# A change to a kernel

A Trainium2 kernel in Tile. Each change is traced through the code before it is run; then its result is given, and at the end why.

## The inputs

From the reference program:

~~~python
kernel_name = 'mk_recurrent_d2_jaxref_r4_2f8faf'
~~~

The reference program's inputs, by name, type and shape:

~~~text
L0_attn_x: float32 [2, 2048, 256]
L0_attn_qkv_w: float32 [256, 768]
L0_attn_qkv_b: float32 [768]
L0_attn_rq_w: float32 [256, 64]
L0_attn_rq_b: float32 [64]
L0_attn_rkv_w: float32 [256, 128]
L0_attn_rkv_b: float32 [128]
L0_attn_rout_w: float32 [64, 256]
L0_attn_rout_b: float32 [256]
L0_attn_out_w: float32 [256, 256]
L0_attn_out_b: float32 [256]
L0_attn_gl_w: float32 [16, 1]
L0_attn_gr_w: float32 [16, 1]
L0_ffn_Wr: float32 [8, 256]
L0_ffn_W1: float32 [8, 256, 1024]
L0_ffn_b1: float32 [8, 1024]
L0_ffn_Wo: float32 [1024, 256]
L0_ffn_bo: float32 [256]
L0_ffn_gamma: float32 [256]
L0_ffn_beta: float32 [256]
L1_attn_ln1_g: float32 [256]
L1_attn_ln1_b: float32 [256]
L1_attn_w_qkv: float32 [256, 768]
L1_attn_b_qkv: float32 [768]
L1_attn_w_out: float32 [256, 256]
L1_attn_b_out: float32 [256]
L1_attn_ln2_g: float32 [256]
L1_attn_ln2_b: float32 [256]
L1_attn_w1: float32 [256, 1024]
L1_attn_b1: float32 [1024]
L1_attn_w2: float32 [1024, 256]
L1_attn_b2: float32 [256]
L1_ffn_wqkv: float32 [2, 256, 1536]
L1_ffn_q_scale: float32 [2, 64]
L1_ffn_k_scale: float32 [2, 64]
L1_ffn_wo: float32 [2, 512, 256]
L1_ffn_ln_g: float32 [2, 256]
L1_ffn_ln_b: float32 [2, 256]
L1_ffn_w1: float32 [2, 256, 1364]
L1_ffn_b1: float32 [2, 1364]
L1_ffn_w2: float32 [2, 682, 256]
L1_ffn_b2: float32 [2, 256]
~~~

## The kernel

This version passes the check below. Parts that the changes do not touch are left out, as marked.

~~~python
from contextlib import ExitStack
import concourse.bass as bass
import concourse.tile as tile
from concourse import mybir
from concourse._compat import with_exitstack
F32 = mybir.dt.float32
AF = mybir.ActivationFunctionType
ALU = mybir.AluOpType
AX = mybir.AxisListType
P = 128
B, S, D = 2, 2048, 256
NT = B * S // P
TPB = S // P
GT = 4
GW = GT * P
NG = NT // GT
GPB = NG // B
E, FF = 8, 1024
I32 = mybir.dt.int32
FT = NT + E - 1
# ... lines 21 to 25 left out
def kernel_body(ctx: ExitStack, tc: tile.TileContext, io: dict, col: dict):
# ... lines 27 to 29 left out
    def sb(pool, shape, tag, bufs=None):
# ... lines 31 to 51 left out
    ati = const.tile([P, NT], I32, name="ati", tag="ati")
# ... lines 53 to 64 left out
    def ln_rsqrt(rs, mv, eps):
        n = mv.shape[1]
        nc.gpsimd.tensor_scalar(rs, mv[:, :, 1], eps, 1.0, ALU.add, ALU.mult)
        nc.gpsimd.tensor_tensor(rs, rs, nhalf[:, 0:n], ALU.pow)
    def normalize(out, in_, mv, rs, i):
        nc.vector.tensor_scalar(out, in_, mv[:, i, 0:1], rs[:, i : i + 1], ALU.subtract, ALU.mult)
    def in_turn(*lanes):
        order = []
        for i, (a, b, lane) in enumerate(lanes):
            total, at = sum(w for w, _ in lane), 0.0
            for w, do in lane:
                order.append((a + (b - a) * (at + w / 2) / total, i, len(order), do))
                at += w
        for _, _, _, do in sorted(order, key=lambda x: x[:3]):
            do()
    def soften(pr, sc, mask, mn):
        nc.vector.tensor_tensor_reduce(pr, sc, mask, 1.0, CAP, ALU.add, ALU.min, mn)
    def weigh16(pool, q, kT, bi, nk, mask, zs, blk, more=None):
        banks = [bank("s") for _ in range(4)]
# ... lines 84 to 139 left out
    def sums():
        return [bank("acc").rearrange("p (b q) -> p b q", q=P) for _ in range(2)]
# ... lines 142 to 146 left out
    def divided(pool, aT, rz):
# ... lines 148 to 152 left out
        for e in range(2):
            h = slice(64 * e, 64 * e + 64)
            nc.vector.tensor_tensor(
# ... lines 156 to 158 left out
                ALU.mult,
            )
        return o
    def project_q(hT, w, q, bq, c):
        mm = bank("s")
# ... lines 164 to 166 left out
        be, bo = bq
        nc.scalar.activation(q[:, :, 0, :], m3, AF.Identity, bias=be[:, c : c + 1], scale=cc("even"))
        nc.vector.tensor_scalar(q[:, :, 1, :], m3, cc("odd"), bo[:, c : c + 1], ALU.mult, ALU.add)
    def project_k(hT, w, kT, bk, c):
        mm = bank("s")
# ... lines 172 to 180 left out
        mm = bank("s")[:, 0 : 2 * P].rearrange("p (b n) -> p b n", b=2)
# ... lines 182 to 194 left out
    def masked_biases(pool, name):
        be = sb(pool, [P, 2], "bqe", 1)
        bo = sb(pool, [P, 2], "bqo", 1)
        b = cols[:, col[name] : col[name] + 2]
        nc.vector.tensor_scalar(be, b, cc("even"), None, ALU.mult)
        nc.vector.tensor_scalar(bo, b, cc("odd"), None, ALU.mult)
# ... lines 201 to 209 left out
        mm = bank("s")[:, 0:D]
# ... lines 211 to 229 left out
    stream = sb(res, [P, NT * D], "stream")
    G = stream.rearrange("p (n d) -> p n d", d=D)
# ... lines 232 to 237 left out
    def rotation_rows(rw, row):
        w = row.rearrange("p (a h d) -> p a h d", a=2, h=2)
        nc.vector.tensor_copy(rw[:, 0:2, :, :], w)
        nc.vector.tensor_scalar(rw[:, 2:4, 0, :], w[:, :, 1, :], -1.0, None, ALU.mult)
# ... lines 242 to 250 left out
    def group(r):
        return slice((r % NG) * GT, (r % NG) * GT + GT)
# ... lines 253 to 258 left out
    def shift(pool, what, r, x, t0=0, nt=GT):
        xs, h = shifted_rows(pool, what, r), x[:, :, P:D]
        b = t0 + nt
        c = min(b, GT - 1)
        nc.sync.dma_start(xs[1:113, t0:b, :], h[0:112, t0:b, :])
        nc.sync.dma_start(xs[113:128, t0:b, :], h[112:127, t0:b, :])
        if t0 < c:
            nc.sync.dma_start(xs[0:1, t0 + 1 : c + 1, :], h[127:128, t0:c, :])
        if b == GT and r % GPB < GPB - 1:
            nc.sync.dma_start(shifted_rows(pool, what, r + 1)[0:1, 0, :], h[127:128, GT - 1, :])
    def gate_head(r):
        x = G[:, group(r), :]
        lane = []
        if r < NG:
# ... lines 273 to 285 left out
            def product(t):
                nc.gpsimd.tensor_tensor(d["sg"][:, t, :], d["sg"][:, t, :], d["yg"][:, t, :], ALU.mult)
# ... lines 288 to 323 left out
    def gate_branch(next_head):
        NR, NM = 2 * NG, 2 * NT
# ... lines 326 to 353 left out
        def weigh64(qT, kT, blk, nk):
            banks = [bank("s") for _ in range(2)]
# ... lines 356 to 394 left out
        x1s, tiles, scores, turns, accs, outs = {}, {}, {}, {}, {}, {}
# ... lines 396 to 414 left out
        def prepare(m):
            l, r, t = m // NT, m // GT, m % GT
            d = tiles[m] = {}
            def begin():
# ... lines 419 to 421 left out
                nc.gpsimd.tensor_tensor(tab, bc(b, 2, [P, 4, 2, 32]), rw[l], ALU.mult)
# ... lines 423 to 452 left out
            def cross(hf):
                if not hf:
                    d["r2"] = sb(pools["scr"], [P, 2, 8, DH], "scr", 5)
                nc.gpsimd.tensor_tensor(
# ... lines 457 to 459 left out
                    ALU.mult,
# ... lines 461 to 468 left out
            def straight():
                nc.vector.tensor_tensor(
# ... lines 471 to 473 left out
                    ALU.mult,
# ... lines 475 to 477 left out
            def scale():
                nc.vector.tensor_tensor(d["sq"], d["sq"], bc(d["inv"], 3, [P, 2, 8, DH]), ALU.mult)
# ... lines 480 to 499 left out
        def sum_block(i):
            n, blk = i // 2, i % 2
            if not blk:
                accs[n] = [
                    bank("acc")[:, 0 : 4 * (DH + 1)].rearrange("p (b u d) -> p b u d", b=2, u=2) for _ in range(2)
# ... lines 505 to 507 left out
        def divide(n):
# ... lines 509 to 514 left out
            for w in range(2):
                nc.vector.tensor_tensor(
                    o[:, :, :, w, :], acc[w][:, :, :, 0:DH], bc(rz[:, w, :, :], 3, [P, 2, 2, DH]), ALU.mult
# ... lines 518 to 534 left out
        def project_tile(n):
# ... lines 536 to 538 left out
            for c in range(4):
                nc.tensor.matmul(
                    mm[:, 0:D],
                    lhsT=oT[:, c // 2, c % 2, :, :].rearrange("p b q -> p (b q)"),
                    rhs=wo[n // NT][:, c, :],
# ... lines 544 to 548 left out
            nc.vector.tensor_tensor(x1s[r][:, t, :], mm[:, 0:D], G[:, n % NT, :], ALU.add)
            if n == NT - 1:
# ... lines 551 to 553 left out
        def finish(n):
            return [(0.5, lambda: divide(n)), (0.5, lambda: turn_out(n)), (1, lambda: project_tile(n))]
        def attention(r):
            lane = []
            for i in range(2 * GT * r, 2 * GT * (r + 1)):
                n, odd = i // 2 - 1, i % 2
                def small(i=i, odd=odd):
                    if i + 1 < 2 * NM:
                        score(i + 1)
                    sum_block(i)
                    if odd and i + 1 < 2 * NM:
                        divide(i // 2)
                lane += [(1, lambda i=i: turn_weights(i)), (1, lambda: None), (1.5, small)]
# ... lines 567 to 571 left out
        def forward(r, t0=0, nt=GT):
            d = {}
            l, g = r // NG, r % NG
            ts, w = range(t0, t0 + nt), nt * P
            def begin():
                d["x1"] = x1s[r]
                shift(pe, "xs_b", r, d["x1"], t0, nt)
                d["mv"] = sb(pe, [P, GT, 2], "f_mv", 2)
                d["rs"] = sb(pe, [P, GT], "f_rs", 2)
                d["h2"] = sb(pe, [P, GT, P], "h2", 1)
# ... lines 582 to 584 left out
            def norm(t):
                xs = shifted["xs_b", r]
                normalize(d["h2"][:, t, :], d["x1"][:, t, 0:P], d["mv"], d["rs"], t)
                normalize(xs[:, t, :], xs[:, t, :], d["mv"], d["rs"], t)
            def turn(c):
                tp = bank("tp")
                for i, t in enumerate(ts):
                    nc.tensor.transpose(
                        tp[:, i * P : (i + 1) * P], shifted["xs_b", r][:, t, :] if c else d["h2"][:, t, :], ident
# ... lines 594 to 597 left out
                else:
                    nc.vector.tensor_scalar(out, tp[:, 0:w], cc(f"d_lg{l}", c), cc(f"d_lb{l}", c), ALU.mult, ALU.add)
            def widen(cs):
# ... lines 601 to 610 left out
                for c in cs:
# ... lines 612 to 618 left out
                    nc.vector.scalar_tensor_tensor(
                        d["u"][0:n, c, 0:w], linear, cc(f"d_b1a{l}", c, n), ge[0:n], ALU.add, ALU.mult
                    )
            def narrow(t):
                x1, i = d["x1"][:, t, :], t - t0
# ... lines 624 to 633 left out
                nc.vector.tensor_tensor(G[:, g * GT + t, :], mm[:, 0:D], x1, ALU.add)
            lane = [(0.1, begin), (3, lambda: None)]
            lane += [(0.7, lambda t=t: moments(t)) for t in ts]
            lane += [(1, lambda: ln_rsqrt(d["rs"][:, t0 : t0 + nt], d["mv"][:, t0 : t0 + nt, :], 1e-5))]
            lane += [(0.5, lambda: None)]
            lane += [(0.7, lambda t=t: norm(t)) for t in ts]
            lane += [(0.7, lambda c=c: turn(c)) for c in range(2)] + [(0.5, lambda: None)]
            lane += [(3.4, lambda c=c: widen(range(c, c + 2))) for c in range(0, HC, 2)]
            if r % NG == NG - 1:
                lane.append((0, (lambda: load_w1(1)) if r < NG else load_c_w1))
            lane += [(2.6, lambda t=t: narrow(t)) for t in ts]
            if l:
                gg = G[:, g * GT + t0 : g * GT + t0 + nt, :]
                lane.append((0.5, lambda: nc.scalar.activation(gg, gg, AF.Silu)))
            if r % NG == NG - 1:
                lane.append((0, (lambda: load_w2(1)) if r < NG else load_c_w2))
# ... lines 650 to 653 left out
        lanes = []
        for r in range(NR):
            lanes.append((r, r + 1, attention(r)))
            ahead = [prepare(m) for m in range(GT * r + 2, min(GT * r + GT + 2, NM))]
            if r == NG - 1:
                ahead.insert(2, [(0, lambda: load_wqkv(1)), (4, lambda: rotation_rows(rw[1], row1)), (4, lambda: None)])
# ... lines 660 to 662 left out
            lanes.append((r, r + (1 if r < NR - 1 else 0.5), sum(ahead, [])))
            if r < NR - 1:
                head = next_head if not r else gate_head(r + 1)
                lanes.append((r - 0.2 if r and r + 1 < NG else r, r + (0.45 if r else 0.35), head))
            if r < NR - 2:
                lanes.append((r + 1.25, r + 2.65, forward(r)) if r < NR - 3 else (r + 1.25, r + 2.35, forward(r)))
        return [prepare(m) for m in range(2)], begin, lanes, forward(NR - 2), [step for _, step in finish(NM - 1)], forward(NR - 1)
    ctx.enter_context(tc.manual_schedule(engines=ordered))
    with ExitStack() as l0_ctx:
        def pool(name, bufs, side, ctx=l0_ctx):
# ... lines 673 to 676 left out
        oh = sb(l0, [P, NT, E], "oh")
# ... lines 678 to 682 left out
        cst_r = sb(ph, [P, GT, D], "sg", 1).rearrange("p t d -> p (t d)")[:, 0 : 2 * (NT * E + E)]
# ... lines 684 to 688 left out
        for g in range(NG):
            xn.append(sb(xp, [P, GT, D], "xn", NG))
# ... lines 691 to 710 left out
        before = cst_a[:, 520:648]
        starts = cst_a[:, 648 : 648 + NT]
        places = cst_a[:, 648 + NT : 648 + NT + FT]
        along, down = (cst_a[:, 648 + NT + FT + a :][:, 0:n] for a, n in ((0, P), (P, 1)))
# ... lines 715 to 718 left out
        nc.vector.tensor_scalar(brq[:, 0:1], cc("a_brq"), cc("even"), None, ALU.mult)
        nc.vector.tensor_scalar(brq[:, 1:2], cc("a_brq"), cc("odd"), None, ALU.mult)
        logits = bank("acc")[:, 0 : NT * E].rearrange("p (t e) -> p t e", e=E)
        def prep(g):
# ... lines 723 to 730 left out
            def scales():
                ln_rsqrt(d["rs"], d["mv"], 1e-5)
                nc.gpsimd.tensor_tensor(d["off"], d["mv"][:, :, 0], d["rs"], ALU.mult)
                nc.gpsimd.tensor_scalar(d["off"], d["off"], -1.0, 0.0, ALU.mult, ALU.add)
# ... lines 735 to 757 left out
        def choose(half):
            ts = slice(half * NT // 2, (half + 1) * NT // 2)
            o, lg, shape = oh[:, ts, :], logits[:, ts, :], [P, NT // 2, E]
            mx = sb(l0, [P, NT // 2], "mx", 2)
            nc.vector.tensor_reduce(mx, lg, AX.X, ALU.max)
            nc.vector.tensor_tensor(o, lg, bc(mx, 2, shape), ALU.is_equal)
            nc.vector.tensor_tensor(o, o, bc(desc, 1, shape), ALU.mult)
# ... lines 765 to 767 left out
        def route():
# ... lines 769 to 783 left out
            def ranks():
                mm = bank("s")
                n = NT * E
# ... lines 787 to 793 left out
                d["rank"] = sb(xr, [P, NT, E], "rank")
# ... lines 795 to 797 left out
            def ends():
                need = sb(xr, [P, E, NT], "need")
                nc.vector.tensor_tensor(need, bc(d["total"], 2, [P, E, NT]), bc(starts, 1, [P, E, NT]), ALU.is_gt)
                ends = [sb(xr, [P, E], f"ends{i}") for i in range(2)]
                nc.vector.tensor_reduce(ends[0], need, AX.X, ALU.add)
                tiles = sb(xr, [P, E], "tiles")
                nc.vector.tensor_copy(tiles, ends[0])
                k, b = 1, 0
                while k < E:
                    nc.vector.tensor_copy(ends[1 - b][:, 0:k], ends[b][:, 0:k])
                    nc.vector.tensor_tensor(ends[1 - b][:, k:E], ends[b][:, k:E], ends[b][:, 0 : E - k], ALU.add)
                    k, b = 2 * k, 1 - b
                d["end"], first = ends[b], ends[1 - b]
                nc.vector.tensor_tensor(first, d["end"], tiles, ALU.subtract)
                nc.vector.tensor_scalar(first, first, float(P), None, ALU.mult)
                d["first"] = first
# ... lines 814 to 821 left out
            def places_of():
                row = d["rank"]
                nc.vector.tensor_tensor(row, row, bc(d["first"], 1, [P, NT, E]), ALU.add)
                nc.vector.tensor_tensor(row, row, oh, ALU.mult)
                at, f, p = (sb(xr, [P, NT], n) for n in ("at", "f", "p"))
                nc.vector.tensor_reduce(at, row, AX.X, ALU.add)
                nc.vector.tensor_scalar(f, at, 1.0 / P, -0.5 + 0.5 / P, ALU.mult, ALU.add)
                nc.vector.tensor_scalar(f, f, 1.5 * 2.0**23, None, ALU.add)
                nc.vector.tensor_scalar(f, f, -1.5 * 2.0**23, None, ALU.add)
                nc.vector.tensor_scalar(p, f, -float(P), None, ALU.mult)
# ... lines 832 to 834 left out
            def tokens_of(g):
                if not g:
                    d["mm"] = bank("s")[:, 0 : 2 * FT]
                ts = slice(g * GT, (g + 1) * GT)
                one = sb(xr, [P, GT, P], "one", 2)
                nc.vector.tensor_tensor(
                    one, bc(d["p"][:, ts], 2, [P, GT, P]), bc(along, 1, [P, GT, P]), ALU.is_equal
# ... lines 842 to 844 left out
                nc.vector.tensor_tensor(
                    here, bc(d["f"][:, ts], 2, [P, GT, FT]), bc(places, 1, [P, GT, FT]), ALU.is_equal
                )
                nc.vector.tensor_tensor(num[:, :, 0, :], here, bc(starts[:, ts], 2, [P, GT, FT]), ALU.mult)
                nc.scalar.activation(here, here, AF.Copy, scale=down)
                for t in range(GT):
                    n = g * GT + t
                    nc.tensor.matmul(
# ... lines 853 to 856 left out
                        stop=(n == NT - 1),
# ... lines 858 to 860 left out
                nc.vector.tensor_copy(both, d["mm"].rearrange("p (a f) -> p a f", a=2))
# ... lines 862 to 865 left out
            lane += [(1, f) for f in (counts, ranks, ends, experts_of, places_of)]
            return lane + [(0.7, lambda g=g: tokens_of(g)) for g in range(NG)] + [(0.5, sources)]
# ... lines 868 to 891 left out
        def expert(i):
# ... lines 893 to 905 left out
            def first():
# ... lines 907 to 925 left out
            def second(half):
# ... lines 927 to 938 left out
            def end():
                y = d["y"]
                normalize(y, y, d["mv"], d["rs"], 0)
                nc.gpsimd.tensor_tensor(y, y, late["gamma"], ALU.mult)
                nc.gpsimd.tensor_tensor(y, y, late["beta"], ALU.add)
                nc.sync.dma_start(ysort[i * P : (i + 1) * P, :], y)
            return begin, first, lambda: second(0), lambda: second(1), end
# ... lines 946 to 960 left out
        groups, values, zss, accs, scores, turns, outs, ends = {}, {}, {}, {}, {}, {}, {}, {}
        def head(g):
            d = groups[g] = {}
# ... lines 964 to 966 left out
            def begin():
# ... lines 968 to 973 left out
                if gi:
                    nc.gpsimd.tensor_copy(d["kT"][:, :, 0:P], groups[g - 1]["kT"][:, :, GW:])
                    nc.gpsimd.tensor_copy(d["pooled"], groups[g - 1]["pooled"])
                    nc.gpsimd.tensor_copy(d["rk"], groups[g - 1]["rk"])
# ... lines 978 to 984 left out
            def latent_queries():
# ... lines 986 to 997 left out
                nc.vector.tensor_scalar(rq[:, :, 1, :], mm, cc("odd"), brq[:, 1:2], ALU.mult, ALU.add)
            def latent_keys():
# ... lines 1000 to 1023 left out
                nc.vector.scalar_tensor_tensor(d["rv"], mm[:, 0:32], 1.0 / 32, brv, ALU.mult, ALU.add)
# ... lines 1025 to 1031 left out
        def score_latent(n, banks):
            g, t = n // GT, n % GT
            rq, rk = groups[g]["rq"], groups[g]["rk"]
# ... lines 1035 to 1059 left out
        def scale_latent(n):
# ... lines 1061 to 1063 left out
            nc.vector.tensor_tensor(pr, pr, bc(zl, 3, [P, 2, 2, 64]), ALU.mult)
        def turn_latent(n):
            pr, _ = scores.pop(("latent", n))
# ... lines 1067 to 1073 left out
        def total_latent(n):
            accs[n] = sums()
            pt, rv = turns.pop(("latent", n)), groups[n // GT]["rv"]
# ... lines 1077 to 1087 left out
        def score(i):
# ... lines 1089 to 1091 left out
            d = groups[n // GT]
# ... lines 1093 to 1104 left out
        def latent_out(n):
            d = outs[n] = {}
            def take():
                d["latT"] = sb(pa, [64, 2, 64], "latT")
                for v in range(2):
# ... lines 1110 to 1112 left out
                    first, second = (cols[h, col[name] : col[name] + 1] for name in ("first", "second"))
                    nc.scalar.activation(lat, acc[:, :, 0, :], AF.Copy, scale=first)
                    nc.vector.scalar_tensor_tensor(lat, acc[:, :, 1, :], second, lat, ALU.mult, ALU.add)
            def spread():
# ... lines 1117 to 1134 left out
                nc.gpsimd.tensor_tensor(d["g2"], rem, bc(gr, 1, [P, 16, 16]), ALU.mult)
            return take, spread
        def finish(n):
            d = outs[n]
            def take():
# ... lines 1140 to 1144 left out
            def divide():
                d["o"] = divided(pa, d["aT"], zss.pop(n))
            lo = lambda: d["o"].rearrange("p b v s d -> p (b v s) d")
            def weigh():
                d["g1"] = sb(pa, [P, 16, 16], "g1")
                nc.gpsimd.tensor_tensor(d["g1"], lo(), bc(gl, 1, [P, 16, 16]), ALU.mult)
# ... lines 1151 to 1156 left out
            def mix():
                nc.vector.tensor_scalar(d["gate"], d["gate"], 1.0, None, ALU.add)
                nc.vector.reciprocal(d["gate"], d["gate"])
                nc.vector.tensor_tensor(lo(), lo(), bc(d["gate"], 2, [P, 16, 16]), ALU.mult)
                nc.gpsimd.tensor_tensor(lo(), lo(), d["rem"], ALU.add)
            def back():
# ... lines 1163 to 1168 left out
            return [take, divide, weigh, gate, mix, back, out]
        def attention(g):
            lane = []
            none = lambda: None
            for n in range(GT * g, GT * (g + 1)):
                divide, weigh, gate, mix, back, out = ends[n - 1] if n else [none] * 6
                take_latent, spread = latent_out(n)
                take, *ends[n] = finish(n)
                ahead = [none] * 3
                if n + 1 < NT:
                    ahead = [lambda f=f, n=n: f(n + 1) for f in (scale_latent, turn_latent, project_values)]
                def small(i, before):
                    turn(i, 1)
                    for f in before:
                        f()
                    if i + 2 < 2 * NT:
                        score(i + 2)
                    total(i)
                first, second = (lambda i=i: turn(i, 0) for i in (2 * n, 2 * n + 1))
                latent = [lambda n=n: total_latent(n), take_latent]
                lane += [(1, first), (1.2, none), (0.8, divide), (0.3, weigh), (0.5, none)]
                lane += [(2.4, lambda n=n, latent=latent: small(2 * n, latent)), (0.3, gate), (1, none), (0.6, spread), (2, none)]
                lane += [(1, second), (0.3, ahead[0]), (0.3, mix), (1.7, none)]
                lane += [(2.4, lambda n=n: small(2 * n + 1, [])), (0.5, take), (0.7, none), (0.6, ahead[2]), (0.7, none)]
                lane += [(0.4, back), (0.7, none), (0.3, ahead[1]), (0.7, none), (0.5, out), (0.5, none)]
            return lane
        in_turn(*((0.4 * g, 0.4 * g + 1.6, prep(g)) for g in range(NG)), (3, 3.1, [(1, lambda: choose(0))]))
        ahead = [lambda: project_values(0), lambda: score(0), lambda: score(1)]
        in_turn((0, 1, route()), (0.1, 0.6, head(0)), (0.75, 1.1, [(1, f) for f in ahead]))
# ... lines 1198 to 1201 left out
        weight = sum(w for w, _ in flow) / sum(shares)
# ... lines 1203 to 1205 left out
            pools["tiles"] = tiles_ctx.enter_context(tc.tile_pool(name="tiles", bufs=2, side="right"))
# ... lines 1207 to 1211 left out
        for g in range(NG):
            lanes = [(0, 1, attention(g))]
            if g < NG - 1:
                lanes.append((0.05, 0.75, head(g + 1)))
            share, due = [], due + weight * shares[g]
            while flow and (due > 0 or g == NG - 1):
                due -= flow[0][0]
                share.append(flow.pop(0))
            if g == NG - 1:
                share.append((0.1, experts_done))
            if share:
                lanes.append((0, shares[g] if g == NG - 1 else 1, share))
            if g == NG - 2:
                lanes.append((0.5, 1, [(1, lambda: load_wqkv(0)), (1, load_rotation)]))
            if g == NG - 1:
                first, second = first_tiles
                (_, fetch), *rest = gate_head(0)
                lanes += [(0.02, 0.04, [(1, fetch), (1, lambda: rotation_rows(rw0, row0))])]
                at = shares[g]
                lanes += [(at, 0.62, rest), (0.64, 1, next_head[:AHEAD])]
                lanes += [(0.66, 0.96, first), (0.85, 1.2, second)]
                lanes.append((1, 1.2, [(1, lambda i=i: ends[NT - 1][i]()) for i in range(6)]))
            in_turn(*lanes)
    wd = ctx.enter_context(tc.tile_pool(name="wd", bufs=1, side="left"))
    pe = ctx.enter_context(tc.tile_pool(name="pe", bufs=2, side="left"))
    def main_branch(open_pc):
        pc = None
        bout = b2 = bv = bq = zero_v = None
        def constants():
            nonlocal bout, b2, bv, bq, zero_v
            t = sb(pe, [P, TPB - GT, 4, 32], "base", 1).rearrange("p n a d -> p (n a d)")
            nc.sync.dma_start(t[:, 0:512], io["rows_c"].to_broadcast([P, 512]))
# ... lines 1244 to 1253 left out
        groups, values, zss, accs, scores, turns, outs, ends = {}, {}, {}, {}, {}, {}, {}, {}
# ... lines 1255 to 1258 left out
        def head(g):
            d = groups[g] = {}
# ... lines 1261 to 1267 left out
            def scales():
                v, rs, r2 = d["mv"][:, :, 1], d["rs"], d["r2"]
                ln_rsqrt(rs, d["mv"], 1e-5)
                nc.gpsimd.tensor_tensor(r2, rs, rs, ALU.mult)
                nc.gpsimd.tensor_tensor(r2, r2, v, ALU.mult)
                nc.gpsimd.tensor_scalar(r2, r2, 1e-5, 1.0, ALU.add, ALU.mult)
                nc.gpsimd.tensor_tensor(r2, r2, nhalf[:, 0:GT], ALU.pow)
                nc.gpsimd.tensor_tensor(r2, r2, rs, ALU.mult)
# ... lines 1276 to 1289 left out
            def keys(c):
                if not c:
                    d["kT"] = [room(g, f"kT{v}", P + GW) for v in range(2)]
                    for v, kT in enumerate(d["kT"]):
                        if gi:
                            nc.gpsimd.tensor_copy(kT[:, 64:P], groups[g - 1]["kT"][v][:, GW + 64 :])
# ... lines 1296 to 1309 left out
        def affine(out, tp, c, scale, shift):
            if c:
                nc.scalar.activation(out, tp, AF.Identity, bias=cc(shift, c), scale=cc(scale, c))
            else:
                nc.vector.tensor_scalar(out, tp, cc(scale, c), cc(shift, c), ALU.mult, ALU.add)
        def project_values(n):
            values[n] = project_v(pc, groups[n // GT]["hT"], cw["qkv"], bv, n % GT)
        def score(i):
            n, blk = i // 2, i % 2
            if not blk:
                zss[n] = sb(pc, [P, 2, 2, 4], "zs", 3)
            g, zs = groups[n // GT], zss[n]
            bi = 2 * (n % GT) + blk
            banks = [bank("s")[:, 0 : 2 * P].rearrange("p (v n) -> p v n", v=2) for _ in range(4)]
            for v in range(2):
                for st, sc in enumerate(banks):
                    h = slice(32 * st, 32 * st + 32)
                    nc.tensor.matmul(
                        sc[:, v, :],
                        lhsT=g["q"][v][h, bi, :, :].rearrange("p e q -> p (e q)"),
                        rhs=g["kT"][v][h, 64 + 64 * bi : 192 + 64 * bi],
                        start=True,
                        stop=True,
                    )
            scores[i] = []
            for st, sc in enumerate(banks):
                pr = sb(pc, [P, 2, 2, 64], "pr", 8)
                mn = sb(pc, [P, 2], "mn", 16)
                for v in range(2):
                    soften(
                        pr[:, :, v, :],
                        sc[:, v, :].rearrange("p (k j) -> p k j", j=64),
                        mask_c.rearrange("p (k j) -> p k j", j=64),
                        mn[:, v : v + 1],
                    )
                for v in range(2):
                    w = pr[:, :, v, :]
                    nc.scalar.activation(
                        w, w, AF.Exp, bias=mn[:, v : v + 1], scale=-1.0, accum_out=zs[:, v, blk, st : st + 1]
                    )
                scores[i].append(pr)
        def turn_weights(i):
            turns[i] = []
            for j, prs in enumerate((scores[i][0:2], scores.pop(i)[2:4])):
                tp = bank("tp")
                for a, pr in enumerate(prs):
                    for k in range(2):
                        at = (2 * a + k) * P
                        nc.tensor.transpose(
                            tp[:, at : at + P], pr[:, k, :, :].rearrange("p v j -> p (v j)"), ident
                        )
                pt = sb(pc, [P, 2, 2, P], "pt", 2)
                copy(j, pt.rearrange("p a k q -> p (a k q)"), tp)
                turns[i] += [pt[:, a, :, :] for a in range(2)]
        def total(i):
            n, blk = i // 2, i % 2
            if not blk:
                accs[n] = sums()
            before_v = values[n - 1] if n % TPB else zero_v
            vs = [(before_v, 1), (values[n], 0), (values[n], 1)][blk : blk + 2]
            collect16(turns.pop(i), accs[n], blk, 2, [vt[:, h, :] for vt, h in vs])
        def finish(n):
            d = {}
            g, t = n // GT, n % GT
            def take():
                nc.vector.reciprocal(zss[n], zss[n])
                d["aT"] = sums_out(pc, accs.pop(n))
            def divide():
                d["o"] = divided(pc, d["aT"], zss.pop(n))
            def back():
                d["oT"] = turned_out(pc, d["o"].rearrange("p b v s d -> p b (v s d)"))
            def out():
                if not t:
                    groups[g]["y"] = sb(pe, [P, GT, D], "x1", 3)
                nc.vector.tensor_tensor(
                    groups[g]["y"][:, t, :], times_out(d["oT"], cw["out"]), groups[g]["x"][:, t, :], ALU.add
                )
            return [take, divide, back, out]
        def attention(g):
            lane = []
            none = lambda: None
            for n in range(GT * g, GT * (g + 1)):
                divide, back, out = ends[n - 1] if n else [none] * 3
                take, *ends[n] = finish(n)
                ahead = (lambda n=n: project_values(n + 1)) if n + 1 < NT else none
                def small(i):
                    if i + 2 < 2 * NT:
                        score(i + 2)
                    total(i)
# ... lines 1399 to 1408 stand in the diff
            def moments(t):
                if t == t0:
                    d["mv"] = sb(pc, [P, GT, 2], "f_mv")
                    d["rs"] = sb(pc, [P, GT], "f_rs")
                ln_moments(pc, d["mv"], t, [groups[g]["y"][:, t, :]])
            def norm(t):
                if t == t0:
                    d["h2"] = sb(pc, [P, GT, D], "h2", 1)
                y = groups[g]["y"][:, t, :]
                normalize(d["h2"][:, t, :], y, d["mv"], d["rs"], t)
                nc.gpsimd.tensor_tensor(y, y, b2, ALU.add)
            def turn(c):
                if not c:
                    d["h2T"] = sb(pe, [P, 2, GW], "h2T", 1)
                tp = bank("tp")
                for i, t in enumerate(ts):
                    nc.tensor.transpose(tp[:, i * P : (i + 1) * P], d["h2"][:, t, c * P : (c + 1) * P], ident)
                affine(d["h2T"][:, c, 0:w], tp[:, 0:w], c, "c_ln2_g", "c_ln2_b")
            def again(t):
                if (t - t0) % 2 == 0:
# ... lines 1429 to 1434 stand in the diff
                    d["m"] = [u[:, c, :] for c in range(HC)] + [sb(pe, [P, GW], "ge") for _ in range(8 - HC)]
                for c in cs:
                    mm = bank("s")[:, 0:w]
                    for k in range(2):
                        nc.tensor.matmul(
                            mm,
                            lhsT=cw["w1"][:, k, c * P : (c + 1) * P],
                            rhs=d["h2T"][:, k, 0:w],
                            start=(k == 0),
                            stop=(k == 1),
                        )
                    nc.scalar.activation(d["m"][c][:, 0:w], mm, AF.Gelu, bias=cc("c_b1", c))
            def narrow(t):
                mm = bank("s")[:, 0:D]
                i = t - t0
                for c in range(8):
                    nc.tensor.matmul(
# ... lines 1452 to 1460 stand in the diff
            lane += [(1, lambda: None)]
# ... lines 1462 to 1472 stand in the diff
            if g < NG - 1:
                lanes.append((g + 0.02, g + 0.72, head(g + 1)))
# ... lines 1475 to 1484 stand in the diff
        pools["tasks"] = pd_ctx.enter_context(tc.tile_pool(name="pd", bufs=2, side="left"))
        def open_pc():
            pd_ctx.close()
            tiles_ctx.close()
            return end_ctx.enter_context(tc.tile_pool(name="pc", bufs=2, side="left"))
        head_c, enter, begin_c, next_c, lanes_c, finale = main_branch(open_pc)
        begin_d()
        end, start = 2 * NG, 2 * NG + 0.12
        lanes = list(lanes_d)
        lanes.append((end - 0.52, end, head_c))
        lanes.append((end - 0.75, end, last_but_one[:-6]))
        none = lambda: None
        steps = [divide_d, none, turn_d, none, project_d, enter, begin_c, none, next_c, none]
        lanes.append((end, start, [(1, step) for step in steps]))
        lanes.append((end, start, last_but_one[-6:]))
        lanes.append((start + 0.05, start + 1.25, last_d))
        lanes += [(start + a, start + b, lane) for a, b, lane in lanes_c]
        in_turn(*lanes)
        finale()
def _constants():
    import numpy as np
    i, j = np.arange(P)[:, None], np.arange(P)[None, :]
    r = i % 64
    j3 = np.arange(192)[None, :]
    mask_a = [np.where((j3 >= np.maximum(r, low)) & (j3 < r + 128), 0.0, BIG) for low in (1, 0)]
    mask_c = np.where(j <= r + 64, 0.0, BIG)
    mask_d = np.where((j3 >= r) & (j3 <= r + 128), 0.0, BIG)
    mask_lat = np.where(j - 64 < r // 32, 0.0, BIG)
    desc = np.broadcast_to(E - np.arange(E), (P, E))
    starts = np.broadcast_to(P * np.arange(NT), (P, NT))
    places = np.broadcast_to(np.arange(FT), (P, FT))
    cst = np.concatenate([np.eye(P), mask_c, mask_d], 1).astype(np.float32)
    cst_a = np.concatenate([*mask_a, mask_lat, desc, i < j, starts, places, np.broadcast_to(j, (P, P)), i], 1).astype(np.float32)
    te, e8 = np.arange(NT * E), np.arange(E)
    same = te[:, None] % E == np.concatenate([te, e8])[None, :] % E
    upto = np.concatenate([te // E, np.full(E, NT)])[None, :] > te[:, None] // E
    cst_r = (same & upto).astype(np.float32)
    f = np.float32
    half = np.arange(0, DH, 2, dtype=f)
    inv_freq = (f(1.0) / (f(10000.0) ** (half / f(DH)))).astype(f)
    t = np.arange(S, dtype=f)
    freqs = t[:, None] * inv_freq[None, :]
    base = (half + f(0.4 * DH)) / f(1.4 * DH)
    power = (t - f(S // 2)) / f(64.0)
    scale = base[None, :] ** power[:, None]
    cos, sin = np.cos(freqs), np.sin(freqs)
    rot = np.stack([f(-8.0) * cos * scale, cos / scale, f(-8.0) * sin * scale, sin / scale], 1).astype(f)
    return cst, cst_a, cst_r, np.ascontiguousarray(rot)
_DIRECT = [
    "L0_attn_x", "L0_attn_qkv_w", "L0_attn_rq_w", "L0_attn_rkv_w",
    "L0_ffn_Wo", "L1_attn_w_qkv", "L1_attn_w1", "L1_attn_w2",
    "L1_ffn_wqkv",
]
def _layout(a):
    import numpy as np
    d = {n: a[n] for n in _DIRECT}
    d["WrT"] = a["L0_ffn_Wr"].T
    w1 = a["L0_ffn_W1"].reshape(E, 2, P, FF).transpose(0, 2, 1, 3).reshape(E, P, 2 * FF)
    b1 = a["L0_ffn_b1"].reshape(E, FF // P, P).transpose(0, 2, 1)
    d["W1b"] = np.concatenate([w1, b1], 2)
    d["cst"], d["cst_a"], d["cst_r"], d["rot"] = _constants()
    w1 = np.zeros((2, D, 2 * HC - 1, P), np.float32)
    lin, gate = (a["L1_ffn_w1"][..., HID * h : HID * (h + 1)] for h in range(2))
    full = HC - 1
    w1[:, :, 0 : 2 * full : 2] = gate[..., : full * P].reshape(2, D, full, P)
    w1[:, :, 1 : 2 * full : 2] = lin[..., : full * P].reshape(2, D, full, P)
    w1[:, :, 2 * full, : HID - full * P] = lin[..., full * P :]
    w1[:, :, 2 * full, 64 : 64 + HID - full * P] = gate[..., full * P :]
    d["d_w1"] = w1.reshape(2, D, (2 * HC - 1) * P)
    w2 = np.zeros((2, HC * P, D), np.float32)
    w2[:, :HID] = a["L1_ffn_w2"]
    d["d_w2"] = w2
    d["d_wo"] = a["L1_ffn_wo"].reshape(2, 2, 2, 2, DH, D).transpose(0, 3, 2, 1, 4, 5).reshape(2, INNER, D)
    col, parts = {}, []
    def add(name, v):
        v = np.asarray(v, np.float32).reshape(-1)
        n = -(-v.size // P)
        c = np.zeros(n * P, np.float32)
        c[: v.size] = v
        col[name] = sum(p.shape[1] for p in parts)
# ... lines 1565 to 1570 left out
    add("first", odd == 0)
    add("second", odd == 1)
# ... lines 1573 to 1603 left out
    d["rows_c"] = row(a["L1_attn_b_out"], a["L1_attn_b2"])
# ... lines 1605 to 1623 left out
~~~

## The check

Each version is built for the chip and then run in the instruction-level simulator with its race detector on. The run must end, and the outputs must be finite and agree with the reference within bounds. A version can fail by a data race, a semaphore race, a deadlock, NaN or inf, wrong values, a read of memory that it has not written, or a refusal by the build. The simulator fills memory that was never written with NaN and refuses most reads of bytes that still belong to an earlier tile. Tile gives a tile its slot at its first write; tiles of one tag take their slots in the order in which the code first writes them, while other ready work may be reordered; a deadlock over slots is found when the kernel is built. The race detector takes semaphore waits and drains, with what follows from them, as order. Queue order serves between TensorE's matmuls and transposes, except in the row-tile case below; on another engine it does not order a compute instruction's write after an earlier compute instruction's read, whatever the distance. It also counts as data races, when nothing orders them, two engines on one PSUM bank and 32-partition quadrant, reads included; two matmuls from different row tiles of one tiling mode into one bank and quadrant; and two Pool instructions in which different Q7 cores both read or both write the same 16 partitions, the cores being counted from each operand's start partition. A wait on an engine's compute instruction covers its earlier compute instructions. Most reads of SBUF or PSUM bytes last written under another tensor's name are refused, padding included.

## Change 1, to the kernel above

~~~diff
--- before.py
+++ after.py
@@ -1399,10 +1399,15 @@
                 first, second = (lambda i=i: turn_weights(i) for i in (2 * n, 2 * n + 1))
                 lane += [(1, first), (1.2, none), (0.7, divide), (0.6, none)]
                 lane += [(1.2, lambda n=n: small(2 * n)), (1.8, none), (0.5, back), (1, none)]
+                if n == NT - 1:
+                    lane += [(1, second), (0.5, none), (0.5, out), (0, last_rows[0]), (0.3, last_rows[1]), (0.3, last_rows[2]), (0.7, none)]
+                    lane += [(1.2, lambda n=n: small(2 * n + 1)), (0.3, take), (0.5, none)]
+                    continue
                 lane += [(1, second), (2, none)]
                 lane += [(1.2, lambda n=n: small(2 * n + 1)), (0.3, take), (0.8, none), (0.5, out), (0.8, none), (1, ahead), (0.6, none)]
             return lane
         def forward(g, t0=0, nt=GT):
+            single = nt == 1
             d = {}
             ts = range(t0, t0 + nt)
             w = nt * P
@@ -1429,6 +1434,10 @@
                     d["rr"] = sb(pe, [P, GT, P], "xs_b", 2).rearrange("p (a b) n -> p a (b n)", a=2)
                 d["r", t] = d["rr"][:, (t - t0) % 2, :]
                 nc.sync.dma_start(d["r", t], rows_r[:, g * GT + t, :])
+            def gated(t):
+                out = groups[g]["y"][:, t, :]
+                nc.gpsimd.tensor_tensor(out, out, G[:, g * GT + t, :], ALU.mult)
+                nc.gpsimd.tensor_tensor(out, out, d["r", t], ALU.add)
             def widen(cs):
                 if not cs[0]:
                     u = sb(pe, [P, HC, GW], "u", 1)
@@ -1452,9 +1461,12 @@
                         mm, lhsT=d["m"][c][:, i * P : (i + 1) * P], rhs=cw["w2"][:, c, :], start=(c == 0), stop=(c == 7)
                     )
                 out = groups[g]["y"][:, t, :]
-                nc.vector.tensor_tensor(out, mm, out, ALU.add)
-                nc.gpsimd.tensor_tensor(out, out, G[:, g * GT + t, :], ALU.mult)
-                nc.gpsimd.tensor_tensor(out, out, d["r", t], ALU.add)
+                if single:
+                    nc.vector.tensor_tensor(d["h2"][:, t, :], mm, G[:, g * GT + t, :], ALU.mult)
+                    nc.vector.tensor_tensor(out, d["h2"][:, t, :], out, ALU.add)
+                else:
+                    nc.vector.tensor_tensor(out, mm, out, ALU.add)
+                    gated(t)
                 nc.sync.dma_start(yout[:, g * GT + t, :], out)
             lane = [(0.7, lambda t=t: moments(t)) for t in ts]
             lane += [(0.5, lambda: ln_rsqrt(d["rs"][:, t0 : t0 + nt], d["mv"][:, t0 : t0 + nt, :], 1e-5))]
@@ -1462,11 +1474,17 @@
             lane += [(0.7, lambda t=t: norm(t)) for t in ts] + [(0.3, lambda: None)]
             lane += [(0.7, lambda c=c: turn(c)) for c in range(2)] + [(0.7, lambda: None)]
             lane += [(3.4, lambda c=c: widen((c, c + 1))) for c in range(0, 8, 2)]
-            lane += [(0, lambda t=t: again(t)) for t in ts]
+            if single:
+                lane.insert(0, (0, lambda: again(t0)))
+                lane.append((1, lambda: gated(t0)))
+            else:
+                lane += [(0, lambda t=t: again(t)) for t in ts]
             return lane + [(3.4, lambda t=t: narrow(t)) for t in ts]
         def begin():
             project_values(0)
             score(0)
+        pair, before_last, alone = forward(NG - 1, 0, 2), forward(NG - 1, 2, 1), forward(NG - 1, 3, 1)
+        last_rows = [f for _, f in before_last]
         lanes = []
         for g in range(NG):
             lanes.append((g, g + 1, attention(g)))
@@ -1475,10 +1493,16 @@
             if g < NG - 3:
                 lanes.append((g + 1.27, g + 2.6, forward(g)))
         lanes += [(NG - 1.73, NG - 0.6, forward(NG - 3)), (NG - 0.73, NG - 0.25, forward(NG - 2))]
-        lanes.append((NG - 0.24, NG, forward(NG - 1, 0, 2)))
+        lanes.append((NG - 0.24, NG, pair[:-2]))
         def finale():
-            in_turn((0, 0.6, [(1, step) for step in ends[NT - 1]]), (0, 1, forward(NG - 1, 2, 1)))
-            in_turn((0, 1, forward(NG - 1, 3, 1)))
+            divide, back, out = ends[NT - 1]
+            (_, first), (_, second) = pair[-2:]
+            (_, _, _, _, norm_b, _, turn_b, turn_b2, _, *widen_b, gated_b, narrow_b) = last_rows
+            (rows_c, mom_c, scale_c, _, norm_c, _, turn_c, turn_c2, _, *widen_c, gated_c, narrow_c) = [f for _, f in alone]
+            order = [rows_c, first, norm_b, divide, turn_b, turn_b2, second, back, widen_b[0], out, mom_c, scale_c]
+            order += [*widen_b[1:], gated_b, norm_c, turn_c, turn_c2, narrow_b, *widen_c, gated_c, narrow_c]
+            for step in order:
+                step()
         return [(0.1, constants)] + head(0), enter, begin, lambda: score(1), lanes, finale
     with ExitStack() as end_ctx:
         pd_ctx = ExitStack()
~~~

### Trace

1. The diff, hunk by hunk.
 - `attention`: for `n == NT - 1` the tail becomes `second`, `out`, `last_rows[0..2]`, `small(2n+1)`, `take`, then `continue`.
 - `forward`: `single = nt == 1`.
 - `gated(t)`: two gpsimd ops on `y[:, t, :]`, reading `G` and `d["r", t]` (tag "xs_b", 2 slots).
 - `narrow`: for `single`, writes `d["h2"][:, t, :]` (tag "h2", pool `pc`, 1 slot) from PSUM `mm` times `G`, then adds it into `out`; otherwise as before, through `gated`.
 - Lane: for `single`, `again` goes first and `gated` goes before `narrow`.
 - `pair`, `before_last`, `alone` are built once; the last lane takes `pair[:-2]`.
 - `finale`: an explicit list of steps in place of two `in_turn` calls.

2. Do the unpackings match? A single lane holds `again`, `moments`, `ln_rsqrt`, the empty step of `lane += [(1, lambda: None)]`, `norm`, empty, two `turn`, empty, four `widen`, `gated`, `narrow`: 15 entries. `(_, _, _, _, norm_b, _, turn_b, turn_b2, _, *widen_b, gated_b, narrow_b)` puts `norm_b` at index 4, the turns at 6 and 7, and four widens in the star. The list for `alone` uses the same indices. `pair[-2:]` is `narrow(0)` and `narrow(1)`. `last_rows` is bound before the first `attention(g)` call, so the closure finds it.

3. Is the arithmetic the same? Before: ((mm + y + b2) * G) + r, with b2 added in `norm`. Now `gated` makes (y + b2) * G + r, and `narrow` adds mm * G. The sums are equal up to rounding. `nc.vector.tensor_tensor(d["h2"][:, t, :], mm, G[...], ALU.mult)` has one PSUM input, which the Trainium skill's PSUM page permits for VectorE; gpsimd in `gated` touches only SBUF tiles.

4. Does `last_rows[1]` read y row 2 before it is written? In `attention` at n = NT-1, `divide, back, out = ends[n - 1]`, so `out` is tile NT-2, t = 2 of the last group. It stands before `last_rows[0]`, and `moments(2)` reads after it. In `finale`, `out` of `ends[NT-1]` writes t = 3 and precedes `mom_c`. Both reads have their writer.

5. Slots of "xs_b", 2 of them. The last attention lane weighs 3*16.2 + 13.3 = 61.9; `last_rows[0]` is at about 58.6/61.9, so NG - 0.05. The pair's `again` steps have weight 0 at the end of their lane, at NG. The order is therefore b's `rr`, the pair's `rr`, then c's, from `rows_c`, first in `order`. Can `rows_c` hang? It is a sync DMA and may wait on `second`'s `gated`, or at worst on `gated_b`. Those gpsimd ops need matmuls, y and rows already loaded; none needs a DMA queued after `rows_c` on sync. Only output DMAs stand behind it. No cycle here.

6. Slots of "u" (1), "h2T" (1) and "f_mv". The pair's `u` is last read in `second`, and `widen_b[0]` follows. b's `u` is last read by the matmuls of `narrow_b`, and `*widen_c` follows. `turn_c` takes "h2T" after all of `widen_b`. `mom_c` comes after `norm_b`, so b's statistics are already consumed. The order of `finale` respects all three tags.

7. The slot of "h2". `norm` has `if t == t0: d["h2"] = sb(pc, [P, GT, D], "h2", 1)`. Each `forward` call has its own `d`, so pair, b and c hold three tiles on one slot. The pair's tile is last read by its `turn` transposes inside `pair[:-2]`; its `narrow` takes the non-single branch and does not touch h2. Hence `norm_b` obtains the slot.

8. Now b to c. b's tile is written in `norm_b`, read by `turn_b` and `turn_b2`, and then again by the new lines of `narrow_b`: `d["h2"][:, t, :]` is written from `mm` and read in the add. Where does `narrow_b` stand? `order += [*widen_b[1:], gated_b, norm_c, turn_c, turn_c2, narrow_b, *widen_c, gated_c, narrow_c]`: after `norm_c`. Question: can `norm_c` get the slot first? A release depends on every accessor of the tile, so b's slot is not free until both VectorE ops of `narrow_b` have run. `norm_c` opens with `normalize`, a `nc.vector.tensor_scalar` writing c's h2, and needs that slot.

9. Can `narrow_b` run ahead of `norm_c`? The kernel runs under `tc.manual_schedule(engines=ordered)`; the definition of `ordered` is left out. If VectorE keeps code order, `norm_c`'s write stands in the queue before `narrow_b`'s multiply and add, which alone can release its slot: a cycle inside one engine. If only TensorE keeps code order, `turn_c`'s transposes, which read c's h2, stand before the eight matmuls of `narrow_b`; the transposes wait on `norm_c`, `norm_c` on the release, the release on `narrow_b`, and `narrow_b` on those matmuls. The cycle closes again. It could open, if at all, only if both engines could be freely reordered, which the hand-built interleaving of `in_turn` makes unlikely.

10. Did the old code have this order? The old `finale` finished `forward(NG - 1, 2, 1)` wholly before `forward(NG - 1, 3, 1)`, and its `narrow` left h2 alone. Both the late use and the overlap are new. A second slot would not come from the tag, since `bufs` is the literal 1 in the call.

11. Other places: G is only read in the new `narrow`; the vector add on `out` follows gpsimd's `gated` through the tracked dependency on y; the output DMA follows the add. No race appears.

12. Weighing: arithmetic, indices and the other tags hold up. The single "h2" slot is wanted by `norm_c` while its holder's last use, `narrow_b`, is ordered after. This is met while the kernel is scheduled, before any simulated value, so the forecast is a deadlock over a slot, found by the build. The remaining doubt is the unprinted `ordered`.

Verdict before the run: it deadlocks (chance of passing: 7 in 100).

### Result

The version deadlocked.

~~~text
DeadlockException: Deadlock detected!
Tile h2_34203 (needed by I-34204, InstTensorScalarPtr from kernel.py::70) is waiting for a slot of tag 'h2' (without tag= or offset=, a tile's tag is its name) of pool 'pc' (bufs=1); all of that tag's slots are held by h2_34119.
If the tiles on a line above must be live at the same time, raise bufs= for their tag or give some of them another tag.
  line 1644, in kernel: with tile.TileContext(nc) as tc:
~~~

## Trying a fix

Steps 7 to 9 found it. h2_34203, wanted by I-34204 (InstTensorScalarPtr, kernel.py::70, the line of `normalize`), is the tile of `norm_c`. The holder h2_34119 is b's tile, which `narrow_b` still uses. With bufs=1, the product needs another home; `mm` already exists there, so the new interleaving can stay.

~~~diff
--- before.py
+++ after.py
@@ -1463,6 +1463,6 @@
                 out = groups[g]["y"][:, t, :]
                 if single:
-                    nc.vector.tensor_tensor(d["h2"][:, t, :], mm, G[:, g * GT + t, :], ALU.mult)
-                    nc.vector.tensor_tensor(out, d["h2"][:, t, :], out, ALU.add)
+                    nc.vector.tensor_tensor(mm, mm, G[:, g * GT + t, :], ALU.mult)
+                    nc.vector.tensor_tensor(out, mm, out, ALU.add)
                 else:
                     nc.vector.tensor_tensor(out, mm, out, ALU.add)
~~~

Now b's "h2" is last read by `turn_b2`, which stands before `norm_c`, so the slot comes free in code order. The product is written as fp32 over its own bank: one PSUM input per VectorE operation, no new tile, and the same arithmetic. The bank is held for one more VectorE operation with nothing between. The remaining risk is a hidden wait, chiefly `rows_c` asking early for a third "xs_b" tile; `second` should release one without needing a later sync DMA. Chance of passing: 87 in 100.

The patched version passed the check.

The run confirms that with the product in `mm` the new order builds and passes, `rows_c` first included; the patched version was not run on a chip. The patch cures the fault for the check, and the interleaving of `norm_c` before `narrow_b` stays. What it gives up is the copy of the product outside PSUM: the add now reads `mm` again. That the product is "written as fp32" rests on the left-out body of `bank`.

## Why change 1 failed

The deciding rule, from the code and the message: in a tag with one slot, no access of the old tile may have to wait for the first write of the next tile, be it through data or through the order of an engine's instructions. Here the VectorE operations of `narrow_b` stand in the code after the write of `norm_c`, and its matmuls stand after the transposes of `turn_c`, which read what `norm_c` writes. In the original kernel `narrow` never touched h2, so the `turn` transposes were its last use, and the two single forwards ran one after the other. Either of these alone kept the lines safe.

On a chip. The build stops while the instructions are being ordered, so no program exists and nothing reaches a chip.

The trace in hindsight. Step 8 decided it, and the message bears it out. Recounted: 15 entries in a single lane, 16.2 and 13.3 giving 61.9 in all, and `last_rows[0]` at 58.6.

Step 9 rested on the left-out `ordered`; the result settles that the builder did not reorder its way out. Step 5's finding that `rows_c` makes no cycle holds: the patched version keeps `rows_c` first in `order` and passed.

To carry over. When a change adds a late use of a tile in a one-slot tag and also interleaves two instances of the routine that allocates it, check that the old tile's last access stands before the new tile's first write in the code's order. Where it stands after, follow what it waits for, queue order included: a path back to that first write is a deadlock.
